# A change to a kernel

A Trainium2 kernel in raw Bass. Each change is traced through the code before it is run; then its result is given, and at the end why.

## The inputs

From the reference program:

~~~python
kernel_name = 'mk_conv_attn_hybrid_d2_conv_nchw96_f8f633'
~~~

The reference program's inputs, by name, type and shape:

~~~text
x: float32 [8, 96, 64, 64]
L0_conv_ln1_g: float32 [96]
L0_conv_ln1_b: float32 [96]
L0_conv_skip_scale: float32 [96]
L0_conv_ln2_g: float32 [96]
L0_conv_ln2_b: float32 [96]
L0_conv_skip_scale2: float32 [96]
L0_conv_in_proj_w: float32 [384, 96]
L0_conv_conv2d_w: float32 [192, 1, 3, 3]
L0_conv_conv2d_b: float32 [192]
L0_conv_x_proj_w: float32 [4, 38, 192]
L0_conv_dt_projs_w: float32 [4, 192, 6]
L0_conv_dt_projs_b: float32 [4, 192]
L0_conv_A_logs: float32 [768, 16]
L0_conv_Ds: float32 [768]
L0_conv_out_norm_g: float32 [192]
L0_conv_out_norm_b: float32 [192]
L0_conv_out_proj_w: float32 [96, 192]
L0_conv_cab_w1: float32 [32, 96, 3, 3]
L0_conv_cab_b1: float32 [32]
L0_conv_cab_w2: float32 [96, 32, 3, 3]
L0_conv_cab_b2: float32 [96]
L0_conv_ca_w1: float32 [3, 96, 1, 1]
L0_conv_ca_b1: float32 [3]
L0_conv_ca_w2: float32 [96, 3, 1, 1]
L0_conv_ca_b2: float32 [96]
L1_attn_Wqkv: float32 [96, 288]
L1_attn_bqkv: float32 [288]
L1_attn_Wff: float32 [96, 96]
L1_attn_bff: float32 [96]
L1_ffn_W1: float32 [384, 96]
L1_ffn_b1: float32 [384]
L1_ffn_W2: float32 [96, 384]
L1_ffn_b2: float32 [96]
~~~

## The kernel

This version passes the check below. Parts that the changes do not touch are left out, as marked.

~~~python
import concourse.bass as bass
import numpy as np
from concourse import mybir
from contextlib import ExitStack
F32 = mybir.dt.float32
BF16 = mybir.dt.bfloat16
F16 = mybir.dt.float16
F8 = mybir.dt.float8e5
ALU = mybir.AluOpType
ACT = mybir.ActivationFunctionType
AX_X = mybir.AxisListType.X
NB, C, H, W = 8, 96, 64, 64
L = H * W
DI = 2 * C
DA = 128
DR = DI - DA
NS = 16
# ... lines 18 to 21 left out
PIECE = DT0 + 2 * RANK
# ... lines 23 to 30 left out
CH = 512
NCH = L // CH
RPC = CH // W
SC = 1024
NSC = L // SC
PAD = W + 2
CRR = 16
# ... lines 38 to 43 left out
BRING = 2
# ... lines 45 to 47 left out
POOLED = (2, 5, 7, 10, 13, 15)
# ... lines 49 to 54 left out
def column_map():
    at, cols = 0, {}
# ... lines 57 to 63 left out
    ):
        cols[name] = (at, shape)
        at += int(np.prod(shape))
    return cols, at
def phase_columns():
    at, cols = 0, {}
    for name, shape in (("w_in", (512,)), ("w_x3", (NDIR, 3, XR3)), ("cab1", (3, C)), ("cab2", (3, C))):
        cols[name] = (at, shape)
        at += int(np.prod(shape))
    return cols, at
def setup_columns():
    at, cols = 0, {}
    for name, shape in (("conv_w", (9,)), ("a_log", (6, NS)), ("ds", (2, NDIR)), ("dt_w", (8, 128)), ("sel", (2, NS)), ("w1_t", (HID,)), ("w2_t", (MT, C))):
        cols[name] = (at, shape)
        at += int(np.prod(shape))
    return cols, at
def build(nc, x, weights, phase_weights, setup_weights, out, gate_dram, gn_dram):
    bc_dram = nc.dram_tensor("bc", (NDIR, 2, NS, L), F32, kind="Internal").ap()
    cols, n_cols = column_map()
# ... lines 83 to 86 left out
    def put(name, shape, dt):
        size = int(np.prod(shape[1:])) * (4 if dt == F32 else 2 if dt in (BF16, F16) else 1)
        t = nc.alloc_sbuf_tensor_at(name, shape, dt, offset=place[0])
        place[0] += (size + 31) // 32 * 32
        return t
    wt = put("wt", [128, n_cols], F32)
    conv_w = put("conv_w", [128, 9], F32)
    d_diag = put("d_diag", [128, 2, 128], F32)
# ... lines 95 to 100 stand in the diff
    b1_q8 = put("b1_q8", [128, MT], F8)
    b2_q8 = put("b2_q8", [C, 1], F8)
    b1_q = put("b1_q", [128, MT], F32)
    b2_q = put("b2_q", [C, 1], F32)
    carry = put("carry", [128, NS], F32)
# ... lines 106 to 115 left out
    def col(name, p=128, i=None):
        first, shape = cols[name]
        ap = wt[0:p, first:first + int(np.prod(shape))]
        if len(shape) == 2:
            ap = ap.rearrange("p (a b) -> p a b", a=shape[0])
        if len(shape) == 3:
            ap = ap.rearrange("p (a b c) -> p a b c", a=shape[0], b=shape[1])
        return ap if i is None else ap[:, i:i + 1]
    def phase_col(t, name, p=128):
        first, shape = pcols[name]
        first -= post_col if first >= post_col else x3_col if first >= x3_col else 0
        ap = t[0:p, first:first + int(np.prod(shape))]
# ... lines 128 to 132 left out
    def scol(t, name, p=128):
        first, shape = scols[name]
# ... lines 135 to 149 left out
    ua = big("ua", 0)
    ur = big("ur", KB16)
# ... lines 152 to 156 left out
    hi, mid, low = ([at(f"{n}{i}", [PIECE, L], BF16, o) for i, o in enumerate(where)]
                    for n, where in (("hi", (B1, 4 * KB16)), ("mid", (B1 + HALF, 4 * KB16 + HALF)),
                                     ("low", (C0 + 512 + 4096, 5 * KB16))))
    ya = big("ya", 4 * KB16)
    yr = big("yr", 5 * KB16)
    KB4 = SC * 4
    scan_place = iter(range(B0, B0 + 64 * KB4, KB4))
    def scan_buf(name, ring=None):
        first = [next(scan_place) for _ in range(ring or 1)][0]
# ... lines 166 to 169 left out
    yrc = big("yrc", 0, DR)
    sqa = big("sqa", KB16)
    sqr = big("sqr", 2 * KB16, DR)
    rs = big("rs", 3 * KB16)
    gate_a2 = big("gate_a2", B0)
    gate_r2 = big("gate_r2", B1, DR)
    gn_2 = big("gn_2", B2, C)
    x1 = big("x1", KB16, C)
    cen2 = big("cen2", 2 * KB16, C)
    sq2 = big("sq2", 3 * KB16, C)
    rs2 = big("rs2", 0, C)
# ... lines 181 to 187 left out
    x2 = x1
# ... lines 189 to 207 left out
    with ExitStack() as ctx:
        ps2 = [ctx.enter_context(nc.psum_tensor(f"ps{i}", [128, SC], F32)) for i in range(4)]
        ps = [[t[:, s * CH:(s + 1) * CH] for s in range(SLOTS)] for t in ps2]
        names = """w_loaded w_in_loaded post_w_loaded setup_act setup_dve setup_pool setup_d
        x_nat_in x_tok_in gn_stats gn_dve mean_mm gn_mm gn_act scales_ready x_turned gn_scaled gn_ready
        ln1_mean_mm ln1_centered ln1_squared ln1_var_mm ln1_log ln1_rsqrt ln1_unit ln1_ready pads_zero
        xi_mm xi_out xr_mm xr_out za_mm za_out zr_mm zr_out gn_stored gates_ready gates_stored
        conv_mm u_ready conv_r ur_ready xp_mm xp_hi xp_out xp_rest xp_mid xp_low
        parts_zero bc_stored parts_in
# ... lines 217 to 223 stand in the diff
        t1_mean_mm t1_centered t1_squared t1_var_mm t1_log t1_rsqrt tn_ready tn_one kv_mm kv_copied kvt_mm
        kvt_out m_mm m_out f_mm f_out attn_mm x3_ready
        t2_mean_mm t2_centered t2_squared t2_var_mm t2_log t2_rsqrt q1_ready h_mm h_half h_biased h_quant
        y_mm y_half y_biased y_ready stored""".split()
        S = {n: ctx.enter_context(nc.semaphore(n)) for n in names}
# ... lines 229 to 236 left out
        with nc.Block() as block:
            @block.sync
            def _(sp):
                sp.dma_start(wt[:, :], weights).then_inc(S["w_loaded"], 16)
# ... lines 241 to 245 left out
            def _(act):
                act.wait_ge(S["w_loaded"], 64 + 16 * GROUPS)
                nc.scalar.activation(a_neg[:, :, :], scol(setup, "a_log"), ACT.Exp).then_inc(S["setup_act"], 1)
            @block.vector
# ... lines 250 to 255 stand in the diff
                src = scol(setup, "dt_w", XR3)
                nc.vector.tensor_copy(dt_w[:, 0, :, :], src).then_inc(S["setup_dve"], 1)
                dve.wait_ge(S["setup_dve"], 1)
                nc.vector.tensor_tensor(dt_r[:, :, :], src, dt_w[:, 0, :, :], ALU.subtract).then_inc(S["setup_dve"], 1)
# ... lines 260 to 263 left out
                nc.vector.tensor_reduce(d_sum[:, :], scol(setup, "ds"), AX_X, ALU.add).then_inc(S["setup_d"], 1)
                dve.wait_ge(S["setup_d"], 1)
                for i in range(2):
                    nc.vector.tensor_scalar(d_diag[:, i, :], col("ident"), d_sum[:, i:i + 1], None, ALU.mult)
# ... lines 268 to 275 left out
                nc.vector.tensor_scalar(a_neg[:, :, :], a_neg[:, :, :], -1.0, None, ALU.mult)
                dve.wait_ge(S["setup_pool"], 1)
                w3 = phase_col(w_x3_sb, "w_x3")
                for g in range(2):
                    for order in range(2):
                        for i, src, lo_p, hi_p in ((order, order, 0, 128),
                                                   (2 + order, 2, DR * order, DR * order + DR)):
                            for to, st, first, count in ((NS * g, 2 * g, 3 * NS * order, NS),
                                                         (C_ROW + NS * g, 2 * g + 1, 3 * NS * order, NS),
                                                         (DT0 + RANK * g, 2 * g + order, 6 * NS, RANK)):
                                nc.vector.tensor_copy(w_xp[lo_p:hi_p, i, to:to + count],
                                                      w3[lo_p:hi_p, st, src, first:first + count])
# ... lines 288 to 293 left out
        def sl(j):
            return slice(j * CH, (j + 1) * CH) if isinstance(j, int) else bass.ds(j * CH, CH)
        def rows(j, by=0):
            return slice(j * RPC + by, j * RPC + by + RPC) if isinstance(j, int) else bass.ds(j * RPC + by, RPC)
        def rc(ap):
            return ap.rearrange("p (r w) -> p r w", w=W)
        def staggered(*stages):
            for t in range(NCH + max(lag for lag, _ in stages)):
                for lag, stage in sorted(stages, key=lambda s: -s[0]):
                    if 0 <= t - lag < NCH:
                        stage(t - lag)
        def wait_free(eng, freed, j, slots=1):
            if j >= slots:
                eng.wait_ge(freed, j - slots + 1)
        def ln_sum(pe, j, src, ready, bank, freed, done):
            pe.wait_ge(ready, j + 1)
            wait_free(pe, freed, j)
            pe.matmul(bank[0:C, :], col("ones_c", C), src[0:C, sl(j)], start=True, stop=True).then_inc(done, 1)
        def ln_center(dve, j, src, bank, mean_mm, cen, centered):
            dve.wait_ge(mean_mm, j + 1)
            dve.tensor_tensor(cen[:, sl(j)], src[0:C, sl(j)], bank[0:C, :], ALU.subtract).then_inc(centered, 1)
        def ln_square(act, j, cen, centered, sq, squared):
            act.wait_ge(centered, j + 1)
            act.activation(sq[:, sl(j)], cen[:, sl(j)], ACT.Square).then_inc(squared, 1)
        def ln_root(act, j, bank, var_mm, root, logged, done, p=C):
            act.wait_ge(var_mm, j + 1)
            act.activation(root[:, sl(j)], bank[0:p, :], ACT.Ln, bias=col("eps", p)).then_inc(logged, 1)
            act.wait_ge(logged, j + 1)
            act.activation(root[:, sl(j)], root[:, sl(j)], ACT.Exp, scale=-0.5).then_inc(done, 1)
        def ln_unit(dve, j, cen, root, rooted, unit, done):
            dve.wait_ge(rooted, j + 1)
            dve.tensor_tensor(unit[0:C, sl(j)], cen[:, sl(j)], root[:, sl(j)], ALU.mult).then_inc(done, 1)
        def prep_a(img):
            bank = dict(zip(("turn0", "turn1", "mean", "za", "var", "zr", "xi", "xr"), sum(ps, [])))
            with nc.Block() as block:
                @block.sync
                def _(sp):
                    sp.dma_start(w_in_sb[:, :], phase_weights[:, 0:x3_col]).then_inc(S["w_in_loaded"], 16)
                    sp.wait_ge(S["gn_ready"], NCH)
# ... lines 333 to 338 left out
                        pool.tensor_tensor(conv_diag[:, t, :], col("ident"), conv_w[:, t:t + 1].broadcast_to([128, 128]),
                                           ALU.mult)
                @block.scalar
                def _(act):
                    ln_exp_tables(act)
                    act.wait_ge(S["gn_mm"], 1)
                    act.activation(gn_small[:, 0:32], bank["xr"][0:C, 32:64], ACT.Ln,
                                   bias=col("eps", C)).then_inc(S["gn_act"], 1)
# ... lines 347 to 349 left out
                    def affine(j):
                        act.wait_ge(S["ln1_unit"], j + 1)
                        act.activation(cen1[:, sl(j)], cen1[:, sl(j)], ACT.Identity, bias=col("ln1", C, 1),
                                       scale=col("ln1", C, 0)).then_inc(S["ln1_ready"], 1)
                    def z_out(j):
                        act.wait_ge(S["za_mm"], j + 1)
                        act.copy(gate_a[:, sl(j)], bank["za"]).then_inc(S["za_out"], 1)
                        act.wait_ge(S["zr_mm"], j + 1)
                        act.copy(gate_r[:, sl(j)], bank["zr"][0:DR, :]).then_inc(S["zr_out"], 1)
# ... lines 359 to 363 left out
                def _(dve):
                    for j in range(NCH):
                        dve.bn_stats(rs1[:, 8 * j:8 * j + 6], x_nat[:, sl(j)]).then_inc(S["gn_stats"], 1)
                    dve.wait_ge(S["gn_stats"], NCH)
# ... lines 368 to 373 left out
                    dve.scalar_tensor_tensor(rs1[:, 67:68], rs1[:, 66:67], rs1[:, 66:67], rs1[:, 65:66],
                                             ALU.mult, ALU.add).then_inc(S["gn_dve"], 1)
# ... lines 376 to 379 left out
                    dve.scalar_tensor_tensor(gn_small[:, 32:64], bank["xr"][0:C, 0:32], -1.0, gn_small[:, 0:32],
                                             ALU.mult, ALU.mult).then_inc(S["scales_ready"], 1)
                    dve.wait_ge(S["scales_ready"], 1)
                    def normalise(j):
                        four = lambda ap: ap.rearrange("p (g t) -> p g t", g=4)
                        scale = gn_small[:, 4 * j:4 * j + 4].unsqueeze(2).broadcast_to([C, 4, 128])
# ... lines 386 to 405 left out
                def _(pe):
# ... lines 407 to 416 left out
                    def turn(j):
                        wait_free(pe, S["gn_scaled"], j, 2)
                        for q in range(4):
                            mm = pe.transpose(bank[f"turn{j % 2}"][0:C, q * 128:(q + 1) * 128], x_tok[:, 4 * j + q, :],
# ... lines 421 to 446 left out
        def prep_b():
            xp_bank = [ps[2 + i // SLOTS][i % SLOTS] for i in range(2 * SLOTS)]
            with nc.Block() as block:
# ... lines 450 to 484 left out
                def _(pe):
# ... lines 486 to 496 left out
                    for i in range(2 * NCH):
# ... lines 498 to 504 left out
                        else:
                            by_col = ua[:, :].rearrange("p (h w) -> p w h", w=W)[:, rows(j), :]
# ... lines 507 to 510 left out
                def _(act):
                    act.sem_inc(S["u_ready"], SLOTS)
                    with act.Fori(0, NCH // SLOTS) as pair_of:
# ... lines 514 to 523 left out
                        act.activation(ur[0:DR, part], conv_acc[0:DR, part], ACT.Silu,
                                       bias=col("conv_b", 128, 1)[0:DR, :])
                        turned = ur[DR:128, :].rearrange("p (w h) -> p h w", h=H)[:, bass.ds(pair_of * CRR, CRR), :]
                        act.activation(turned, rc(conv_acc[DR:128, part]), ACT.Silu,
                                       bias=col("conv_b", 128, 1)[DR:128, :]).then_inc(S["ur_ready"], 1)
                    def take(i):
# ... lines 530 to 535 left out
                        act.copy(xf, xp_bank[i % (2 * SLOTS)][0:XROWS, :]).then_inc(S["xp_out"], 1)
                    def middle(i):
                        o, j = divmod(i, NCH)
                        act.wait_ge(S["xp_rest"], i + 1)
                        act.copy(mid[o][:, sl(j)], rest[:, i % SLOTS, :]).then_inc(S["xp_mid"], 1)
# ... lines 541 to 546 left out
                def _(dve):
                    with dve.Fori(0, CONVR) as j:
                        acc = rc(conv_acc[:, bass.ds(j * CRC, CRC)])
                        for t in range(9):
                            tap = pad[1][:, bass.ds(j * CRR + t // 3, CRR), t % 3:t % 3 + W]
                            weight = col("conv_wr")[:, t:t + 1]
                            if t == 0:
                                dve.tensor_scalar(acc, tap, weight, None, ALU.mult).then_inc(S["conv_r"], 1)
# ... lines 555 to 576 left out
        def scan():
            pb, pc, py = ps2[0:2], ps2[2], ps2[3]
            def chunk_at(T, c):
                return c if T < 3 else NSC - 1 - c
            def span(first, n):
                return slice(first, first + n)
            def chunk(t, T, at):
                if T % 3 == 1:
                    return t[:, :].rearrange("p (h w) -> p w h", w=W)[:, span(at * (SC // H), SC // H), :]
                return t[:, span(at * SC, SC)]
            def like(t, T):
                return t.rearrange("p (w h) -> p w h", h=H) if T % 3 == 1 else t
# ... lines 589 to 602 left out
            with nc.Block() as block:
                @block.sync
                def _(sp):
                    def spread_row(T, at, kind, n, dst, landed):
                        if T % 3 < 2:
                            sp.dma_start(dst, bc_dram[2 * (T // 3) + kind, T % 3, n:n + 1, span(at * SC, SC)]
                                         .broadcast_to([128, SC])).then_inc(S[landed], 16)
                        else:
                            for h in range(2):
                                sp.dma_start(dst[DR * h:DR * h + DR, :],
                                             bc_dram[2 * (T // 3) + kind, h, n:n + 1, span(at * SC, SC)]
                                             .broadcast_to([DR, SC])).then_inc(S[landed], 16)
# ... lines 615 to 630 left out
                    def late(i):
                        if i < 4:
                            to_rows(sp, 1, 1, i // 2, i % 2).then_inc(S["bc_stored"], 16)
                        else:
                            p = (i - 4) // 4
                            which = to_parts if i % 2 == 0 else to_parts_dt
                            which(sp, 1, p, i // 2 % 2, (hi, mid, low)[p]).then_inc(S["parts_in"], 16)
# ... lines 638 to 644 left out
                def _(pe):
                    pe.sem_inc(S["summed"], CREDIT)
                    def spread(T, at, bank, n):
                        first = (0, 128, 64)[T % 3]
                        own = slice(0, 3 * NS) if T == 0 else slice(0, XR3)
                        for q in range(2):
                            mm = pe.matmul(bank[:, q * CH:(q + 1) * CH], sel[own, n, first:first + 128],
                                           part_cols(at, 2 * (T // 3), q, own), start=True, stop=True)
                        return mm
                    def pre_dt(T, at):
# ... lines 655 to 657 left out
                        for q in range(2):
                            for i, (k, w) in enumerate(ways):
                                for p in range(3):
                                    mm = pe.matmul(pc[:, q * CH:(q + 1) * CH], dt_w[own, p, w, :],
                                                   part_cols(at, k, q, own), start=(i == 0 and p == 0),
                                                   stop=(i == len(ways) - 1 and p == 2))
                        mm.then_inc(S["pre_mm"], 1)
                    def add_up(g, n):
                        if n == 0:
                            pe.wait_ge(S["y_taken"], g + CREDIT)
                        pe.wait_ge(S["weighted"], g * NS + n + 1 + CREDIT)
                        for q in range(2):
                            mm = pe.matmul(py[:, q * CH:(q + 1) * CH], col("ident"),
                                           state[:, slot(g, n), q * CH:(q + 1) * CH],
                                           start=(n == 0), stop=False)
                        mm.then_inc(S["summed"], 1)
# ... lines 674 to 683 stand in the diff
                                mm = pe.matmul(o, d_diag[:, T // 2, :] if T in (0, 2) else col("ident"),
                                               old[:, sl(2 * at + q)], start=False, stop=True)
                        return mm
                    def steps(T, c, previous, following):
                        g = c + T * NSC
                        at = chunk_at(T, c)
                        for n in range(NS):
# ... lines 691 to 693 left out
                            for m in SUMS_AT[n]:
                                if n >= OWN_FROM:
                                    add_up(g, m)
                                elif previous:
# ... lines 698 to 710 left out
                def _(act):
                    ln_exp_tables(act)
                    for q in ("carried", "y_taken"):
                        act.sem_inc(S[q], CREDIT)
                    def take_y(T, at, g):
                        if g == 0:
# ... lines 717 to 723 stand in the diff
                        act.copy(carry[:, n:n + 1], state[:, slot(g, n), last:last + 1]).then_inc(S["carried"], 1)
                    def softplus_abs(T, g):
                        bias = col("dt_b", 128, T)
                        act.wait_ge(S["pre_mm"], g + 1)
                        act.activation(zexp[:, :], pc[:, :], ACT.Abs, bias=bias).then_inc(S["dt_abs"], 1)
                    def softplus_relu(T, g):
                        act.activation(relu_v[:, :], pc[:, :], ACT.Relu, bias=col("dt_b", 128, T))\
                           .then_inc(S["dt_relu"], 1)
                    def softplus_exp(g):
                        act.wait_ge(S["dt_abs"], g + 1)
                        act.activation(zexp[:, :], zexp[:, :], ACT.Exp, scale=-1.0).then_inc(S["dt_exp"], 1)
                    def softplus_one(g):
                        act.wait_ge(S["dt_exp"], g + 1)
                        act.wait_ge(S["dt_relu"], g + 1)
                        act.activation(pc[:, :], zexp[:, :], ACT.Identity, bias=col("one")).then_inc(S["dt_one"], 1)
                    def softplus_ln(g):
                        act.wait_ge(S["dt_low"], g + 1)
                        act.activation(zexp[:, :], zexp[:, :], ACT.Ln, bias=col("one")).then_inc(S["dt_ln"], 1)
                    def delta_out(g):
                        act.wait_ge(S["du_ready"], g + 1)
                        act.wait_ge(S["decayed"], g * NS)
                        act.copy(delta[:, :], pc[:, :]).then_inc(S["delta_ready"], 1)
                    def steps(T, c, previous, following):
                        g = c + T * NSC
                        for n in range(NS):
# ... lines 749 to 751 left out
                            act.activation(pb[n % 2][:, :] if n in POOLED else decay[:, n % 2, :], delta[:, :], ACT.Exp,
                                           scale=a_neg[:, T, n:n + 1]).then_inc(S["decayed"], 1)
# ... lines 754 to 777 left out
                    act.copy(delta[:, :], pc[:, :]).then_inc(S["delta_ready"], 1)
# ... lines 779 to 782 left out
                def _(dve):
# ... lines 784 to 793 left out
                    def softplus_sum(g):
                        dve.wait_ge(S["dt_high"], g + 1)
                        dve.wait_ge(S["dt_ln"], g + 1)
                        dve.tensor_tensor(pc[:, :], zexp[:, :], pc[:, :], ALU.add).then_inc(S["delta_sum"], 1)
# ... lines 798 to 840 left out
                    dve.tensor_tensor(du[:, :], pc[:, :], u_of(0, 0), ALU.mult).then_inc(S["du_ready"], 1)
                    each_chunk(steps)
                @block.gpsimd
                def _(pool):
                    pool.sem_inc(S["weighted"], CREDIT)
                    pool.sem_inc(S["dbu_pooled"], CREDIT)
                    def times_b(T, c, i):
# ... lines 848 to 850 left out
                        last = POOLED[i - BRING] if i >= BRING else POOLED[i - BRING] - NS
                        pool.wait_ge(S["scanned"], g * NS + last + 1 + CREDIT)
                        pool.tensor_tensor(dbu[:, i % BRING, :], b_sb[:, i % BRING, :], du[:, :], ALU.mult)\
                            .then_inc(S["dbu_pooled"], 1)
                    def steps(T, c, previous, following):
                        g = c + T * NSC
                        for n in range(NS):
# ... lines 858 to 861 left out
                            pool.tensor_tensor(state[:, slot(g, n), :], state[:, slot(g, n), :], c_sb[:, n % CRING, :],
                                               ALU.mult).then_inc(S["weighted"], 1)
                    each_chunk(steps)
        def post_a(img):
            bank = dict(zip(("yr", "on_mean", "on_var", "out", "ln2_mean", "ln2_var", "cab1_0", "cab1_1"),
                            sum(ps, [])))
            with nc.Block() as block:
                @block.sync
                def _(sp):
                    sp.dma_start(gate_a2[:, :], gate_dram[0:DA, :]).then_inc(S["back_in"], 16)
                    sp.dma_start(gate_r2[:, :], gate_dram[DA:DI, :]).then_inc(S["back_in"], 16)
                    sp.dma_start(gn_2[:, :], gn_dram).then_inc(S["back_in"], 16)
                    sp.dma_start(post_w[:, :], phase_weights[:, post_col:n_pcols]).then_inc(S["post_w_loaded"], 16)
                    sp.wait_ge(S["x1_ready"], NCH)
# ... lines 876 to 894 stand in the diff
                        pe.matmul(bank["out"][0:C, :], col("w_out")[:, 0, :], ya[:, sl(j)], start=True, stop=False)
# ... lines 896 to 909 stand in the diff
                    def cab1(j):
                        pe.wait_ge(S["ln2_ready"], min(j + 2, NCH))
                        wait_free(pe, S["sides_out"], j, 2)
                        for t in range(3):
                            mm = pe.matmul(bank[f"cab1_{j % 2}"][0:C, :], phase_col(post_w, "cab1", C)[:, t, :],
                                           cpad[:, rows(j, t), :], start=(t == 0), stop=(t == 2))
                        mm.then_inc(S["cab1_mm"], 1)
# ... lines 917 to 922 left out
                    def cab2(j):
                        pe.wait_ge(S["gelu_out"], min(j + 2, NCH))
                        wait_free(pe, S["cb_out"], j, 2)
                        for t in range(3):
                            mm = pe.matmul(ps[0][j % 2][0:C, :], phase_col(post_w, "cab2", C)[:, t, :],
                                           hs[:, rows(j, t), :], start=(t == 0), stop=(t == 2))
                        mm.then_inc(S["cab2_mm"], 1)
                    staggered((0, cab1), (1, cab1_sum), (3, cab2))
                    pe.wait_ge(S["pooled"], NCH + 1)
# ... lines 932 to 937 left out
                def _(act):
                    ln_exp_tables(act)
                    def yr_copy(j):
                        act.wait_ge(S["yr_mm"], j + 1)
                        act.copy(yrc[:, sl(j)], bank["yr"][0:DR, :]).then_inc(S["yr_copied"], 1)
                    def on_square(j):
# ... lines 944 to 967 stand in the diff
                        for i in range(3):
                            dst, src = (slice(1, W), slice(0, W - 1)) if i == 0 else \
                                (slice(0, W), slice(0, W)) if i == 1 else (slice(0, W - 1), slice(1, W))
                            last = act.activation(hs[32 * i:32 * i + 32, rows(j, 1), dst],
                                                  rc(ps[2][j % 2][32 * i:32 * i + 32, :])[:, :, src],
                                                  ACT.Gelu, bias=col("cab1_b")[32 * i:32 * i + 32, :])
                        last.then_inc(S["gelu_out"], 1)
                    def cab2_out(j):
                        act.wait_ge(S["cab2_mm"], j + 1)
                        act.activation(cb[:, sl(j)], ps[0][j % 2][0:C, :], ACT.Identity,
                                       bias=col("cab2_b", C)).then_inc(S["cb_out"], 1)
                    staggered((1, gelu), (3, cab2_out))
                    act.wait_ge(S["ca1_mm"], 1)
                    act.activation(small[0:SQ3, 17:18], ps[1][0][0:SQ3, 0:1], ACT.Relu, bias=col("ca1_b", SQ3),
                                   scale=1.0 / L).then_inc(S["ca1_out"], 1)
                    act.wait_ge(S["ca2_mm"], 1)
                    act.activation(small[0:C, 18:19], ps[1][1][0:C, 0:1], ACT.Sigmoid,
# ... lines 985 to 990 stand in the diff
                    pool.memset(hs[:, :, :], 0.0).then_inc(S["hs_zero"], 1)
                @block.vector
                def _(dve):
# ... lines 994 to 1021 stand in the diff
                                                 ALU.mult, ALU.add).then_inc(S["x1_skipped"], 1)
                    dve.wait_ge(S["ln2_var_mm"], NCH)
                    side_rows = side[:, :].rearrange("p (r w) -> p r w", w=W)
                    dve.memset(side_rows[0:32, :, 0:1], 0.0).then_inc(S["side_zero"], 1)
                    dve.memset(side_rows[64:96, :, W - 1:W], 0.0).then_inc(S["side_zero"], 1)
                    def sides(j):
                        dve.wait_ge(S["cab1_mm"], j + 1)
                        for i in range(3):
                            dst, src = (slice(1, W), slice(0, W - 1)) if i == 0 else \
                                (slice(0, W), slice(0, W)) if i == 1 else (slice(0, W - 1), slice(1, W))
                            last = dve.tensor_copy(rc(side[32 * i:32 * i + 32, sl(j)])[:, :, dst],
                                                   rc(bank[f"cab1_{j % 2}"][32 * i:32 * i + 32, :])[:, :, src])
                        last.then_inc(S["sides_out"], 1)
                    def pool_sum(j):
                        dve.wait_ge(S["cb_out"], j + 1)
                        dve.tensor_reduce(small[0:C, 20 + j:21 + j], cb[:, sl(j)], AX_X, ALU.add)\
                           .then_inc(S["pooled"], 1)
                    staggered((0, sides), (4, pool_sum))
                    dve.wait_ge(S["pooled"], NCH)
                    dve.tensor_reduce(small[0:C, 16:17], small[0:C, 20:20 + NCH], AX_X, ALU.add)\
                       .then_inc(S["pooled"], 1)
        def post_b(img, b):
            bank = dict(zip(("t1_mean", "t1_var", "kv0", "kv1", "kvt", "m", "f"), sum(ps, [])))
            bank.update(zip(("attn", "t2_mean", "t2_var", "y", "h0", "h1", "h2"), sum(ps, [])))
            with nc.Block() as block:
# ... lines 1047 to 1057 left out
                def _(pe):
                    def kv_proj(j):
                        pe.wait_ge(S["tn_ready"], j + 1)
                        for i in (2 * j, 2 * j + 1):
                            wait_free(pe, S["kv_copied"], i, 2)
                            for q in range(2):
                                t = 2 * i + q
                                mm = pe.matmul(bank[f"kv{i % 2}"][:, q * 2 * C:(q + 1) * 2 * C],
                                               tn[:, t * 128:(t + 1) * 128], col("w_kv", C + 1),
                                               start=True, stop=True)
                            mm.then_inc(S["kv_mm"], 1)
                    def kv_sum(j):
                        pe.wait_ge(S["kv_copied"], 2 * j + 2)
                        for t in range(4 * j, 4 * j + 4):
                            mm = pe.matmul(bank["kvt"][0:C, 0:C], kv[:, t, C:2 * C], kv[:, t, 0:C],
                                           start=(t == 0), stop=(t == GROUPS - 1))
                        if j == NCH - 1:
                            mm.then_inc(S["kvt_mm"], 1)
# ... lines 1076 to 1098 left out
                    def back(j):
                        pe.wait_ge(S["h_quant"], j + 1)
                        wait_free(pe, S["y_half"], j)
                        for m in range(MT):
                            mm = pe.matmul(bank["y"][0:C, :], w2_q[:, m, :], h8[:, j % 2, m, :],
                                           start=(m == 0), stop=(m == MT - 1))
                        mm.then_inc(S["y_mm"], 1)
# ... lines 1106 to 1112 left out
                def _(act):
# ... lines 1114 to 1125 left out
                    act.copy(m_sb[:, :], bank["m"][0:C, 0:C]).then_inc(S["m_out"], 1)
                    def half(j):
                        if j >= 2:
                            act.wait_ge(S["h_biased"], j - 1)
                        for m in range(MT):
                            act.wait_ge(S["h_mm"], j * MT + m + 1)
                            act.copy(h16[:, j % 2, m, :], bank[f"h{m}"]).then_inc(S["h_half"], 1)
# ... lines 1133 to 1138 left out
                    def y_half(j):
# ... lines 1140 to 1142 left out
                        act.copy(y16[:, j % 2, :], bank["y"][0:C, :]).then_inc(S["y_half"], 1)
# ... lines 1144 to 1151 left out
                def _(dve):
                    def weigh(j):
                        if j == 0:
                            dve.wait_ge(S["ca_ready"], 1)
                            dve.wait_ge(S["x1_skipped"], NCH)
                        dve.scalar_tensor_tensor(x1[:, sl(j)], cb[:, sl(j)], small[0:C, 18:19], x1[:, sl(j)],
                                                 ALU.mult, ALU.add).then_inc(S["x2_ready"], 1)
# ... lines 1159 to 1178 left out
                    def bias_relu(j):
                        if j >= 2:
                            dve.wait_ge(S["h_quant"], j - 1)
                        for m in range(MT):
                            dve.wait_ge(S["h_half"], j * MT + m + 1)
                            last = dve.tensor_scalar(h16b[:, j % 2, m, :], h16[:, j % 2, m, :], b1_q[:, m:m + 1],
# ... lines 1185 to 1212 left out
    cols, n = column_map()
    scols, sn = setup_columns()
    pcols, pn = phase_columns()
    wt = _np.zeros((128, n), _np.float32)
    wp = _np.zeros((128, pn), _np.float32)
    ws = _np.zeros((128, sn), _np.float32)
    def put(name, value, p0=0):
        t, (first, shape) = (wt, cols[name]) if name in cols else (wp, pcols[name]) if name in pcols else \
            (ws, scols[name])
        value = _np.asarray(value)
        t[p0:p0 + value.shape[0], first:first + int(_np.prod(shape))] = value.reshape(value.shape[0], -1)
# ... lines 1224 to 1242 left out
        T, TR = 3 * (k // 2) + k % 2, 3 * (k // 2) + 2
# ... lines 1244 to 1262 left out
    on = _np.zeros((128, 2, 2), _np.float32)
# ... lines 1264 to 1295 left out
    row = _np.arange(XR3)
# ... lines 1297 to 1312 left out
    wt, wp, ws = pack(inputs)
# ... lines 1314 to 1321 left out
~~~

## The check

Each version is built for the chip and then run in the instruction-level simulator with its race detector on. The run must end, and the outputs must be finite and agree with the reference within bounds. A version can fail by a data race, a semaphore race, a deadlock, NaN or inf, wrong values, a read of memory that it has not written, or a refusal by the build. The simulator fills memory that was never written with NaN and refuses most reads of bytes that still belong to an earlier tile.

## Change 1, to the kernel above

~~~diff
--- before.py
+++ after.py
@@ -95,6 +95,8 @@
     sel = put("sel", [XR3, NS, 2 * 128], BF16)
     dt_w = put("dt_w", [XR3, 3, 8, 128], BF16)
     a_neg = put("a_neg", [128, 6, NS], F32)
+    fold_w = put("fold_w", [128, 128], F32)
+    halves = put("halves", [128, 2, 128], F32)
     d_sum = put("d_sum", [128, 2], F32)
     w1_q = put("w1_q", [C, HID], F8)
     w2_q = put("w2_q", [128, MT, C], F8)
@@ -217,7 +219,7 @@
         pre_mm dt_abs dt_relu dt_exp dt_one dt_ln dt_low dt_high delta_sum delta_ready du_ready
         b_mm decayed dbu_ready dbu_pooled scanned carried weighted summed y_summed y_taken
         c_in_0 c_in_1 c_in_2 c_in_3 b_in_0 b_in_1
-        back_in yr_mm yr_copied on_mean_mm on_centered on_squared on_var_mm on_log on_rsqrt on_unit on_affine
+        back_in yr_mm yr_copied on_mean_mm on_centered on_squared sq_added on_var_mm on_log on_rsqrt on_unit
         gated out_mm x1_ready ln2_mean_mm ln2_centered ln2_squared ln2_var_mm ln2_log ln2_rsqrt ln2_unit
         cpad_zero side_zero ln2_ready hs_zero cab1_mm sides_out side_mm gelu_out cab2_mm cb_out pooled ca1_mm ca1_out ca2_mm ca_ready
         x_back x1_skipped x2_ready
@@ -250,6 +252,13 @@
             def _(dve):
                 dve.wait_ge(S["w_loaded"], 64 + 16 * GROUPS)
                 nc.vector.tensor_copy(conv_w[:, :], scol(setup, "conv_w"))
+                low, up = col("ident")[:, 0:DR], col("ident")[:, DR:128]
+                nc.vector.tensor_tensor(fold_w[:, 0:DR], low, up, ALU.add)
+                nc.vector.tensor_tensor(fold_w[:, DR:128], low, up, ALU.add)
+                nc.vector.memset(halves[DR:128, 0, :], 0.0)
+                nc.vector.memset(halves[0:DR, 1, :], 0.0)
+                for i in range(2):
+                    nc.vector.tensor_copy(halves[DR * i:DR * i + DR, i, :], col("ident")[DR * i:DR * i + DR, :])
                 for half in range(2):
                     nc.vector.tensor_copy(sel[:, :, half * 128:half * 128 + 128],
                                           scol(setup, "sel", XR3)[:, half, :].unsqueeze(2).broadcast_to([XR3, NS, 128]))
@@ -674,10 +683,14 @@
                         if n == NS - 1:
                             add_y(g // NSC, chunk_at(g // NSC, g % NSC)).then_inc(S["y_summed"], 1)
                     def add_y(T, at):
-                        old = (ua, None, ur, ya, None, yr)[T]
+                        old = (ua, None, ur, ya, None, None)[T]
                         for q in range(2):
                             o = py[:, q * CH:(q + 1) * CH]
-                            if T % 3 == 1:
+                            if T == 5:
+                                by_col = yr[:, :].rearrange("p (h w) -> p w h", w=W)[:, rows(2 * at + q), :]
+                                pe.matmul(o, halves[:, 0, :], yr[:, sl(2 * at + q)], start=False, stop=False)
+                                mm = pe.matmul(rc(o), halves[:, 1, :], by_col, start=False, stop=True)
+                            elif T % 3 == 1:
                                 by_col = ya[:, :].rearrange("p (h w) -> p w h", w=W)[:, rows(2 * at + q), :]
                                 mm = pe.matmul(rc(o), col("ident"), by_col, start=False, stop=True)
                             else:
@@ -717,7 +730,14 @@
                             act.wait_ge(S["parts_in"], 24 * 16)
                             act.wait_ge(S["bc_stored"], 12 * 16)
                         act.wait_ge(S["y_summed"], g + 1)
-                        act.copy(chunk(yr if T % 3 == 2 else ya, T, at), like(py[:, :], T)).then_inc(S["y_taken"], 1)
+                        if T % 3 == 2:
+                            by_col = yr[DR:128, :].rearrange("p (h w) -> p w h", w=W)
+                            act.copy(yr[0:DR, span(at * SC, SC)], py[0:DR, :])
+                            last = act.copy(by_col[:, span(at * (SC // H), SC // H), :],
+                                            py[DR:128, :].rearrange("p (w h) -> p w h", h=H))
+                        else:
+                            last = act.copy(chunk(ya, T, at), like(py[:, :], T))
+                        last.then_inc(S["y_taken"], 1)
                     def carry_on(T, g, n):
                         last = SC - 1 if T < 3 else 0
                         act.wait_ge(S["scanned"], g * NS + n + 1 + CREDIT)
@@ -876,19 +896,18 @@
                     sp.dma_start(x_nat2[:, :], img(xv)).then_inc(S["x_back"], 16)
                 @block.tensor
                 def _(pe):
-                    first = cols["ident"][0] + DR
-                    hi_ = wt[:, first:first + 128]
                     def fold(j):
-                        turned = yr[:, :].rearrange("p (w h) -> p h w", h=H)[:, rows(j), :]
-                        wait_free(pe, S["yr_copied"], j)
-                        pe.matmul(bank["yr"], col("ident"), yr[:, sl(j)], start=True, stop=False)
-                        pe.matmul(rc(bank["yr"]), hi_, turned, start=False, stop=True).then_inc(S["yr_mm"], 1)
-                    def sum_192(j, a, r, name, ready, freed, done):
-                        pe.wait_ge(ready, j + 1)
-                        wait_free(pe, freed, j)
-                        pe.matmul(bank[name], col("ones_di"), a[:, sl(j)], start=True, stop=False)
-                        pe.matmul(bank[name], col("ones_di", DR), r[:, sl(j)],
-                                  start=False, stop=True).then_inc(done, 1)
+                        wait_free(pe, S["on_centered"], j)
+                        pe.matmul(bank["yr"], fold_w[:, :], yr[:, sl(j)], start=True, stop=True)\
+                          .then_inc(S["yr_mm"], 1)
+                        pe.matmul(bank["on_mean"], col("ones_di"), ya[:, sl(j)], start=True, stop=False)
+                        pe.matmul(bank["on_mean"], col("ones_di"), yr[:, sl(j)], start=False, stop=True)\
+                          .then_inc(S["on_mean_mm"], 1)
+                    def var_192(j):
+                        pe.wait_ge(S["sq_added"], j + 1)
+                        wait_free(pe, S["on_log"], j)
+                        pe.matmul(bank["on_var"], col("ones_di"), sqa[:, sl(j)], start=True, stop=True)\
+                          .then_inc(S["on_var_mm"], 1)
                     def out_proj(j):
                         pe.wait_ge(S["gated"], j + 1)
                         wait_free(pe, S["x1_ready"], j)
@@ -896,14 +915,11 @@
                         pe.matmul(bank["out"][0:C, :], col("w_out", DR)[:, 1, :], yrc[:, sl(j)],
                                   start=False, stop=True).then_inc(S["out_mm"], 1)
                     staggered((0, fold),
-                              (1, lambda j: sum_192(j, ya, yrc, "on_mean", S["yr_copied"], S["on_centered"],
-                                                    S["on_mean_mm"])),
-                              (2, lambda j: sum_192(j, sqa, sqr, "on_var", S["on_squared"], S["on_log"],
-                                                    S["on_var_mm"])),
-                              (4, out_proj),
-                              (5, lambda j: ln_sum(pe, j, x1, S["x1_ready"], bank["ln2_mean"], S["ln2_centered"],
+                              (1, var_192),
+                              (3, out_proj),
+                              (4, lambda j: ln_sum(pe, j, x1, S["x1_ready"], bank["ln2_mean"], S["ln2_centered"],
                                                    S["ln2_mean_mm"])),
-                              (6, lambda j: ln_sum(pe, j, sq2, S["ln2_squared"], bank["ln2_var"], S["ln2_log"],
+                              (5, lambda j: ln_sum(pe, j, sq2, S["ln2_squared"], bank["ln2_var"], S["ln2_log"],
                                                    S["ln2_var_mm"])))
                     pe.wait_ge(S["post_w_loaded"], 16)
                     pe.wait_ge(S["cpad_zero"], 2)
@@ -944,24 +960,17 @@
                         act.wait_ge(S["on_centered"], j + 1)
                         act.activation(sqa[:, sl(j)], ya[:, sl(j)], ACT.Square)
                         act.activation(sqr[:, sl(j)], yrc[:, sl(j)], ACT.Square).then_inc(S["on_squared"], 1)
-                    def on_affine(j):
-                        act.wait_ge(S["on_unit"], j + 1)
-                        act.activation(ya[:, sl(j)], ya[:, sl(j)], ACT.Identity, bias=col("on")[:, 0, 1:2],
-                                       scale=col("on")[:, 0, 0:1])
-                        act.activation(yrc[:, sl(j)], yrc[:, sl(j)], ACT.Identity, bias=col("on", DR)[:, 1, 1:2],
-                                       scale=col("on", DR)[:, 1, 0:1]).then_inc(S["on_affine"], 1)
                     def ln2_affine(j):
                         act.wait_ge(S["ln2_unit"], j + 1)
                         act.activation(cpad[:, rows(j, 1), :], rc(cen2[:, sl(j)]), ACT.Identity,
                                        bias=col("ln2", C, 1), scale=col("ln2", C, 0)).then_inc(S["ln2_ready"], 1)
-                    staggered((0, yr_copy), (1, on_square),
-                              (2, lambda j: ln_root(act, j, bank["on_var"], S["on_var_mm"], rs, S["on_log"],
+                    staggered((0, yr_copy), (0, on_square),
+                              (1, lambda j: ln_root(act, j, bank["on_var"], S["on_var_mm"], rs, S["on_log"],
                                                     S["on_rsqrt"], 128)),
-                              (3, on_affine),
-                              (5, lambda j: ln_square(act, j, cen2, S["ln2_centered"], sq2, S["ln2_squared"])),
-                              (6, lambda j: ln_root(act, j, bank["ln2_var"], S["ln2_var_mm"], rs2, S["ln2_log"],
+                              (4, lambda j: ln_square(act, j, cen2, S["ln2_centered"], sq2, S["ln2_squared"])),
+                              (5, lambda j: ln_root(act, j, bank["ln2_var"], S["ln2_var_mm"], rs2, S["ln2_log"],
                                                     S["ln2_rsqrt"])),
-                              (7, ln2_affine))
+                              (6, ln2_affine))
                     act.wait_ge(S["hs_zero"], 1)
                     def gelu(j):
                         act.wait_ge(S["side_mm"], j + 1)
@@ -985,6 +994,10 @@
                                    bias=col("ca2_b", C)).then_inc(S["ca_ready"], 1)
                 @block.gpsimd
                 def _(pool):
+                    for j in range(NCH):
+                        pool.wait_ge(S["on_squared"], j + 1)
+                        pool.tensor_tensor(sqa[0:DR, sl(j)], sqa[0:DR, sl(j)], sqr[:, sl(j)], ALU.add)\
+                            .then_inc(S["sq_added"], 1)
                     pool.wait_ge(S["gated"], NCH)
                     pool.memset(cpad[:, 0:1, :], 0.0).then_inc(S["cpad_zero"], 1)
                     pool.memset(cpad[:, H + 1:H + 2, :], 0.0).then_inc(S["cpad_zero"], 1)
@@ -994,28 +1007,32 @@
                     def on_center(j):
                         dve.wait_ge(S["on_mean_mm"], j + 1)
                         dve.tensor_tensor(ya[:, sl(j)], ya[:, sl(j)], bank["on_mean"], ALU.subtract)
+                        dve.wait_ge(S["yr_copied"], j + 1)
                         dve.tensor_tensor(yrc[:, sl(j)], yrc[:, sl(j)], bank["on_mean"][0:DR, :], ALU.subtract)\
                            .then_inc(S["on_centered"], 1)
                     def on_unit(j):
                         dve.wait_ge(S["on_rsqrt"], j + 1)
-                        dve.tensor_tensor(ya[:, sl(j)], ya[:, sl(j)], rs[:, sl(j)], ALU.mult)
-                        dve.tensor_tensor(yrc[:, sl(j)], yrc[:, sl(j)], rs[0:DR, sl(j)], ALU.mult)\
-                           .then_inc(S["on_unit"], 1)
+                        dve.scalar_tensor_tensor(ya[:, sl(j)], ya[:, sl(j)], col("on")[:, 0, 0:1], rs[:, sl(j)],
+                                                 ALU.mult, ALU.mult).then_inc(S["on_unit"], 1)
+                        dve.scalar_tensor_tensor(yrc[:, sl(j)], yrc[:, sl(j)], col("on", DR)[:, 1, 0:1],
+                                                 rs[0:DR, sl(j)], ALU.mult, ALU.mult).then_inc(S["on_unit"], 1)
                     def gate(j):
                         if j == 0:
                             dve.wait_ge(S["back_in"], 48)
-                        dve.wait_ge(S["on_affine"], j + 1)
-                        dve.tensor_tensor(ya[:, sl(j)], ya[:, sl(j)], gate_a2[:, sl(j)], ALU.mult)
-                        dve.tensor_tensor(yrc[:, sl(j)], yrc[:, sl(j)], gate_r2[:, sl(j)], ALU.mult)\
-                           .then_inc(S["gated"], 1)
+                        dve.wait_ge(S["on_unit"], 2 * j + 1)
+                        dve.scalar_tensor_tensor(ya[:, sl(j)], ya[:, sl(j)], col("on")[:, 0, 1:2], gate_a2[:, sl(j)],
+                                                 ALU.add, ALU.mult)
+                        dve.wait_ge(S["on_unit"], 2 * j + 2)
+                        dve.scalar_tensor_tensor(yrc[:, sl(j)], yrc[:, sl(j)], col("on", DR)[:, 1, 1:2],
+                                                 gate_r2[:, sl(j)], ALU.add, ALU.mult).then_inc(S["gated"], 1)
                     def skip(j):
                         dve.wait_ge(S["out_mm"], j + 1)
                         dve.scalar_tensor_tensor(x1[:, sl(j)], gn_2[:, sl(j)], col("skip", C), bank["out"][0:C, :],
                                                  ALU.mult, ALU.add).then_inc(S["x1_ready"], 1)
-                    staggered((1, on_center), (3, on_unit), (3, gate), (4, skip),
-                              (5, lambda j: ln_center(dve, j, x1, bank["ln2_mean"], S["ln2_mean_mm"], cen2,
+                    staggered((0, on_center), (2, on_unit), (2, gate), (3, skip),
+                              (4, lambda j: ln_center(dve, j, x1, bank["ln2_mean"], S["ln2_mean_mm"], cen2,
                                                       S["ln2_centered"])),
-                              (7, lambda j: ln_unit(dve, j, cen2, rs2, S["ln2_rsqrt"], cen2, S["ln2_unit"])))
+                              (6, lambda j: ln_unit(dve, j, cen2, rs2, S["ln2_rsqrt"], cen2, S["ln2_unit"])))
                     dve.wait_ge(S["x_back"], 16)
                     with dve.Fori(0, NCH) as j:
                         dve.scalar_tensor_tensor(x1[:, sl(j)], x1[:, sl(j)], col("skip2", C), x_nat2[:, sl(j)],
~~~

### Trace

**Step 1. The hunks in order.**
- Allocation: `fold_w` [128,128] F32 (512 B) and `halves` [128,2,128] F32 (1024 B) are put into SBUF.
- Semaphore names: `on_affine` goes, `sq_added` comes, so the count is unchanged.
- Setup, DVE: both tables are built from `col("ident")`.
- `add_y`: T=5 uses two matmuls per half, `halves[:,0]` on natural `yr` and `halves[:,1]` on `by_col`.
- `take_y`: T=2 and 5 store rows 64..127 of `yr` turned, in two ACT copies.
- post_a PE: `fold` uses `fold_w` and also makes the mean; `var_192` is one matmul; lags drop by one.
- post_a ACT: `on_affine` removed, `on_square` at lag 0.
- post_a Pool: adds `sqr` into `sqa[0:DR]`, increments `sq_added`.
- post_a DVE: fused scale and bias, `on_unit` increments twice per chunk, lags drop.

**Step 2. Are the tables right and fully written?** DR=64. `low` has a one at p==m and `up` at p==m+64, so `fold_w[p,m]` is one for p=m and p=m+64, repeated in columns 64..127. The matmul gives row m = yr[m]+yr[m+64]. For `halves`, memsets cover rows 64..127 of table 0 and rows 0..63 of table 1, and the loop copies rows 0..63 of table 0 and rows 64..127 of table 1. The four areas are disjoint and cover everything. Both inputs of the adds start at partition 0, and the copies start at 0 or 64 on both sides. `dve.wait_ge(S["w_loaded"], 64 + 16 * GROUPS)` precedes them. The readers are in later blocks, as are those of `d_diag`, which is written there without an increment. The block boundary's code is not printed.

**Step 3. Does the T=2 store cover `yr`?** SC=1024, H=64, so each chunk has 16 columns. For `at`=0 the lower half writes elements 0..1023; the upper half writes w 0..15 for every h. py rows 64..127 as (w h) are [64,16,64], which matches. At `at`=3 w is 48..63. After four chunks all 4096 elements of both halves are written. Sources and destinations share start partitions 0 and 64. ACT may read PSUM, and the whole [128,1024] `py` was read in one instruction before.

**Step 4. T=5 arithmetic.** It runs g=20..23 with `at`=3..0. For `at`=3, q=0, `sl(6)` is elements 3072..3583, and `rows(6)` is w 48..55. `rc(o)` is [128,8,64] and `by_col` is [128,8,64] in (w,h). `halves[:,0]` adds rows 0..63 only; `halves[:,1]` adds rows 64..127 only. q=1 takes w 56..63, and the store takes w 48..63. The multiplied-by-zero elements are finite because step 3 wrote all of them. Both matmuls have `start=False`, so they add where the n=0 `add_up` with `start` set the bits.

**Step 5. Can the T=5 reads race with the turned stores?** The zero-weighted reads do touch bytes stored by other T=5 chunks. `add_up(g, 0)` has `pe.wait_ge(S["y_taken"], g + CREDIT)`, and ACT seeded CREDIT, so at g=21 takes 0..20 have finished. `take_y(g)` waits `y_summed` at g+1, whose increment is on the last matmul returned by `add_y`. Matmuls complete in program order. So reads of g fall between store g-1 and store g. The unmarked first copy is before `last` in ACT's strict FIFO, and the increment is on `last`. Of this region's old tenants, `low[1]` is covered by the g==0 wait for `parts_in` 24*16. Closed.

**Step 6. post_a mean and banks.** yr is now in spatial order in both halves, so a natural-order fold is correct. The mean over `ya` and all 128 rows of `yr` equals the mean over `ya` and the 64 folded rows. Banks: yr is ps[0][0], on_mean ps[0][1]. fold(0) does not wait; fold(1) waits `on_centered`>=1; fold(7) waits 7. `on_center` waits `yr_copied` at j+1 before its second instruction, so `on_centered` also shows that ACT has read bank yr. Neither bank is rewritten under a reader. DVE changes ya chunk j in place only after `on_mean_mm` j+1, after PE has read it.

**Step 7. Variance and Pool.** ACT writes sqa and then sqr, with the increment on the second; Pool waits `on_squared` j+1. The add has [64,512] operands, all SBUF at partition 0, and no PSUM. PE waits `sq_added` j+1, and the sum of 128 rows is the sum of all 192 squares. Each Q7 core handles its own partitions and successive chunks are disjoint. Aliases: x1 lies over sqa, cen2 over sqr, sq2 over rs, rs2 over yrc. x1 chunk j is written after out_mm, behind gated, on_rsqrt, on_var_mm and sq_added; Pool's and PE's accesses are over. cen2 chunk j comes later still. rs is last read by `on_unit`, before DVE's later ln2_centered that ACT awaits. rs2 chunk j follows ln2_var_mm j, after out_proj j read yrc.

**Step 8. Does the new lag table deadlock?** Trip t. PE runs ln2 var(t-5), ln2 mean(t-4), out(t-3), var(t-1), fold(t). Their inputs come from ACT square(t-5), DVE skip(t-4), gate(t-3), Pool add(t-1) and center(t-1), all of trip t-1; the bank releases are of trip t-1 too. ACT then needs PE of trip t, DVE unit2(t-6) and DVE center2(t-4). DVE unit2(t-6) needs only ACT of t-1, and center2 needs PE of t. The closest loop is ACT `on_square(t)` on DVE `on_center(t)`, which waits `yr_copied(t)`. The sort is stable, so `yr_copy` precedes `on_square` at lag 0. DVE's `on_unit(t-2)` needs ACT root of trip t-1. Trip 0 starts with fold, copy, center, square; trip 7 has every stage through lag 6; the tail only drains. No cycle.

**Step 9. Normalise and gate.** Stable sorting also puts `on_unit` before `gate` at lag 2. At j=0 increments reach 2 and gate waits 1 then 2; at j=3, 7 then 8; at j=7, 15 then 16. All come from DVE, so no second source can meet them. The read of yrc and of ya is thus fenced against the preceding write. Values: ya*scale*rs, then (ya+bias)*gate, the old result. `col("on")` indices match those of the removed activations. All tensor inputs are SBUF starting at partition 0.

**Step 10. cpad and space.** cpad's address is left out. `ln2_affine(j)` covers one row of chunk j+1; it waits `ln2_unit(j)`, which DVE issues in trip j+6, after skip(j+1) in trip j+4 and gate(j+1) in trip j+3. The distances among these stages are unchanged. Pool's memsets still wait gated NCH. SBUF grows by 1536 B; the total cannot be formed from the printed lines.

**Step 11. Weighing.** No fault was found. The riskiest new access is the T=5 `by_col` read of yr beside turned stores, closed by `pe.wait_ge(S["y_taken"], g + CREDIT)` and `act.wait_ge(S["y_summed"], g + 1)`. What remains open is the unseen space total and unseen aliases. The forecast is a pass.

Verdict before the run: it passes the check (chance of passing: 86 in 100).

### Result

The version passed the check. It also gave the right result on a Trainium2 chip.

## Why change 1 passed

A near version failed with a data race:

~~~text
PsumBankConflict: PSUM bank conflict (core 0): PE WRITE(ps3) and the earlier PE WRITE(ps3) both use PSUM bank 6, partitions 0-31, and nothing orders them: the earlier instruction is PE instruction #1508 and engine PE is only synchronized with PE instructions through #1483. PSUM collision: two Tensor Engine matmuls from different row tiles (stationary operands at SBUF partitions 0 and 64, tiling mode 64x128) write the same PSUM bank quadrant (partitions 0-127 and 0-127) without ordering. The PE array runs different row tiles of one tiling mode concurrently; on trn2 this is NRT error 1004 (PSUM_COLLISION) at 4 or more fp32 columns per matmul and silently wrong sums at 1-2 columns.
[cut]
~~~

From that version to this one:

~~~diff
--- before.py
+++ after.py
@@ -97,4 +97,5 @@
     a_neg = put("a_neg", [128, 6, NS], F32)
     fold_w = put("fold_w", [128, 128], F32)
+    halves = put("halves", [128, 2, 128], F32)
     d_sum = put("d_sum", [128, 2], F32)
     w1_q = put("w1_q", [C, HID], F8)
@@ -255,4 +256,8 @@
                 nc.vector.tensor_tensor(fold_w[:, 0:DR], low, up, ALU.add)
                 nc.vector.tensor_tensor(fold_w[:, DR:128], low, up, ALU.add)
+                nc.vector.memset(halves[DR:128, 0, :], 0.0)
+                nc.vector.memset(halves[0:DR, 1, :], 0.0)
+                for i in range(2):
+                    nc.vector.tensor_copy(halves[DR * i:DR * i + DR, i, :], col("ident")[DR * i:DR * i + DR, :])
                 for half in range(2):
                     nc.vector.tensor_copy(sel[:, :, half * 128:half * 128 + 128],
@@ -683,7 +688,7 @@
                             o = py[:, q * CH:(q + 1) * CH]
                             if T == 5:
-                                by_col = yr[DR:128, :].rearrange("p (h w) -> p w h", w=W)[:, rows(2 * at + q), :]
-                                pe.matmul(o, col("ident", DR), yr[0:DR, sl(2 * at + q)], start=False, stop=False)
-                                mm = pe.matmul(rc(o), col("ident")[DR:128, :], by_col, start=False, stop=True)
+                                by_col = yr[:, :].rearrange("p (h w) -> p w h", w=W)[:, rows(2 * at + q), :]
+                                pe.matmul(o, halves[:, 0, :], yr[:, sl(2 * at + q)], start=False, stop=False)
+                                mm = pe.matmul(rc(o), halves[:, 1, :], by_col, start=False, stop=True)
                             elif T % 3 == 1:
                                 by_col = ya[:, :].rearrange("p (h w) -> p w h", w=W)[:, rows(2 * at + q), :]
~~~

The place closest to breaking is the pair of matmuls for T == 5 in `add_y`. Both write the same half of `py`, with no wait between them, and each must contribute only one half of `yr`.

The near version selected the halves by slicing the contraction: `col("ident", DR)` with `yr[0:DR, ...]`, then `col("ident")[DR:128, :]` with rows 64 to 127. Its message names stationary operands at SBUF partitions 0 and 64, tiling mode 64x128, both writing bank 6 of ps3. `py` is `ps2[3]`, so bank 6 is its q = 0 half.

The deciding rule is stated by the message and by the Trainium skill's page on PSUM: two row tiles of one tiling mode may not write one bank and quadrant unordered. MATMULs starting and completing in program order does not suffice there.

This version passes `halves[:, 0, :]` and `halves[:, 1, :]`, both [128, 128] from partition 0, with all 128 rows of `yr`. Each matmul takes all the array's rows, so no two row tiles exist. The unwanted half is multiplied by zeros, written by the two `memset` lines, and `yr` is finite because T = 2 filled both its halves.

The changed version passed the simulator and gave the right result on a chip; the near version on a chip is not run.

The trace in hindsight. The forecast was right. Steps 2 to 4 establish the values: tables fully written, `yr` filled by T = 2, and each half added once. Step 4 implies that both matmuls span all 128 rows, since it counts the elements multiplied by zero, yet never asks about row tiles, and step 11 ranks the turned stores as the main risk; the near run shows the pair of writes into `py` was the closer one. Step 10 argued about `cpad` with its address left out and left the space total open; step 2 leaned on the unprinted block boundary. The pass settles that the build finds the space and that the checker sees no race from aliases or the boundary.

To carry over. When a change adds two matmuls that accumulate into one PSUM bank and quadrant from different partition halves, check the start partition and row count of each stationary operand: 64-row operands at partitions 0 and 64 are different row tiles and, in one tiling mode, collide unless ordered, while full 128-row operands with zeroed halves do not.
